# A change to a kernel

A Trainium2 kernel in raw Bass. Each change is traced through the code before it is run; then its result is given, and at the end why.

## The inputs

The reference program's inputs, by name, type and shape:

~~~text
x: float32 [3125, 128]
src: int32 [53125]
dst: int32 [53125]
L0_gnn_Mw: float32 [3, 128, 256]
L0_gnn_Mb: float32 [3, 128]
L0_gnn_Uw: float32 [3, 128, 1664]
L0_gnn_Ub: float32 [3, 128]
L0_gnn_bn_g: float32 [3, 128]
L0_gnn_bn_b: float32 [3, 128]
L0_gnn_mix_w: float32 [3, 128, 128]
L0_gnn_mix_b: float32 [3, 128]
L0_gnn_ln_g: float32 [3, 128]
L0_gnn_ln_b: float32 [3, 128]
~~~

## The kernel

This version passes the check below. Parts that the changes do not touch are left out, as marked.

~~~python
import math
import concourse.bass as bass
from concourse import mybir
from contextlib import ExitStack
FP32 = mybir.dt.float32
BF16 = mybir.dt.bfloat16
I32 = mybir.dt.int32
ALU = mybir.AluOpType
ACT = mybir.ActivationFunctionType
AX = mybir.AxisListType
P = 128
class Signal:
    def __init__(self, sem, per_layer, before=0):
        self.sem, self.per_layer, self.before = sem, per_layer, before
    def at(self, layer, k):
        return layer * self.per_layer + (self.before + k)
class Chain:
    def __init__(self, eng, sem):
        self.eng, self.sem, self.n = eng, sem, 0
    def step(self, ins):
        ins.then_inc(self.sem, 1)
        self.n += 1
    def wait(self):
        self.eng.wait_ge(self.sem, self.n)
    def restart(self):
        if self.n:
            self.wait()
            self.eng.sem_clear(self.sem)
            self.n = 0
def slot_plan(n_nodes, n_edges, n_tiles):
    mean = (n_edges - n_nodes) / n_nodes
    tail, law, beyond = 1.0, math.exp(-mean), []
    for k in range(4 * int(mean) + 64):
        tail -= law
        beyond.append(n_nodes * max(tail, 0.0))
        law *= mean / (k + 1)
    plan = []
    for t in range(n_tiles):
        most = 0.05 if t == 0 else P * t
        plan.append(next(k for k, b in enumerate(beyond) if b <= most))
    return [max(k, 8) for k in plan[::-1]], beyond
def ranks_over(beyond, n_nodes, k):
    if k >= len(beyond):
        return 0
    return math.ceil(beyond[k] + 2 * math.sqrt(beyond[k] * (1 - beyond[k] / n_nodes)))
def build(nc, x, src, dst, w_p, b_p, w_q, w_h, w_u, w_mix, v_cols, out):
    N, D = x.shape
    L = w_mix.shape[0]
    E = src.shape[0]
    T = -(-N // P)
    NP = T * P
    LAST = N - (T - 1) * P
    PADS = NP - N
    EP, EC = 125, E // 125
    HC = 25
    HCH = EC // HC
    PLAN, BEYOND = slot_plan(N, E, T)
    KW = PLAN[T - 1]
    LENT = PLAN[0]
    PLAN[T - 1] = KW - LENT
    assert PADS and PLAN[T - 1] > 0
    FEW = P - 16
    SHARED = {}
# ... lines 64 to 67 left out
    OWN_K = PLAN[T - 1]
# ... lines 69 to 90 left out
    NOV = -(-filled // P)
    OWN = {}
# ... lines 93 to 99 left out
    NL = T - 1 + len(SHARED[T - 1])
    STRIDE = 8
    WL = KW + STRIDE
    NW = -(-(E // STRIDE + 1) // 16) * 16
    RW = D + KW + 4
    NODE, DEG, ARCS, START = (KW + i for i in range(4))
    BATCHES = [(0, 7), (7, 13), (13, 19), (19, T)]
    SP_LEN = STRIDE * (NW - 1) + WL
    BINS = 64
    BB = BINS // 4
    GW = 4
    GROUPS, own_slots, shared_slots = [], [], []
    TOP_SHARED = len(SHARED[T - 1])
    EARLY = {6 + 2 * i: (lo, min(lo + GW, TOP_SHARED)) for i, lo in enumerate(range(0, TOP_SHARED, GW))}
    PLAN_T = PLAN[:T - 1] + [OWN_K]
    AT = range(T - 11, T - 3)
    WIDE = range(T - 7, T - 3)
    assert all(PLAN_T[t] - 1 >= (18 if t in WIDE else 16) for t in AT)
    for a in (0, 1, 2, 3):
        own_slots.append(4)
        shared_slots.append(range(0))
        GROUPS.append((AT[a % 2 * 4], -2, a // 2, 4))
    for t in range(T):
        k0 = 2 if t in AT else 0
        full, rest = divmod(PLAN_T[t] - k0, GW)
        sizes = [GW] + [rest] * (rest > 0) + [GW] * (full - 1)
        if t == T - 1:
            full, rest = divmod(PLAN_T[t] - 3, GW)
            sizes = [GW] * full + [rest] * (rest > 0) + [1] * 3
        left, s0 = len(SHARED[t]) if t in SHARED and t < T - 1 else 0, 0
        for j, nk in enumerate(sizes):
            sh = 0 if t < T - 1 and j == 0 else min(left, nk)
            own_slots.append(nk - sh)
            shared_slots.append(range(s0, s0 + sh))
# ... lines 134 to 138 left out
        if t in EARLY:
            lo, hi = EARLY[t]
            own_slots.append(0)
            shared_slots.append(range(lo, hi))
            GROUPS.append((T - 1, -1, 0, hi - lo))
    NG = len(GROUPS)
    R = 14
    W = 2 * D + 1
    slot_before, slot_total = [], [0] * R
    kept_to = [sum(k > 0 for k in own_slots[:n + 1]) for n in range(NG)]
    for n in range(NG):
        slot_total[n % R] += 16 * own_slots[n]
        slot_before.append(slot_total[n % R])
    tile_groups = [[n for n, g in enumerate(GROUPS) if g[0] == t and g[1] >= 0] for t in range(T)]
    early_groups = [n for n, g in enumerate(GROUPS) if g[1] == -1]
    AHEAD = [n for n, g in enumerate(GROUPS) if g[1] == -2]
    END = {tile_groups[t][-1]: t for t in range(T)}
    CLOSE = {tile_groups[t][-1]: t for t in range(T - 1)}
    CH = [(max(c - 4, 0), min(4, c)) for c in range(T, 0, -4)]
    NC = len(CH)
    chunk_of = {t: c for c, (t0, nt) in enumerate(CH) for t in range(t0, t0 + nt)}
    tiles_done = [sum(nt for _, nt in CH[:c]) for c in range(NC)]
    INV_N = 1.0 / N
    BN_EPS, LN_EPS, STD_EPS, SLOPE, DELTA = 1e-5, 1e-5, 1e-30, 0.01, 4.0
    ctx = ExitStack()
    with ctx:
        def sb(name, shape, dt=FP32):
            return ctx.enter_context(nc.sbuf_tensor(name, shape, dt))
        def sem(name):
            return ctx.enter_context(nc.semaphore(name))
        src_pad = nc.dram_tensor("src_pad", [SP_LEN], I32).ap()
        windows = nc.dram_tensor("windows", [NW, WL], I32).ap()
        rank_dram = nc.dram_tensor("rows_by_rank", [NP, RW], FP32).ap()
        p0_table = nc.dram_tensor("p_by_node", [NP, W], FP32).ap()
        p_table = nc.dram_tensor("p_by_rank", [NP, 2 * D], FP32).ap()
        wide = sb("wide_ident", [P, LAST + P])
        ident, shift = wide[:, LAST:], wide[:, 0:P]
        ones_d = sb("ones_d", [P, P])
        centre = sb("centre", [P, P])
# ... lines 178 to 216 left out
        G = sb("G", [P, R, GW, W])
        G_flat = G[:, :, :, :].rearrange("p r k f -> p (r k f)")
        def carver(flat, size):
            taken = [0]
            def carve(n):
                at = taken[0]
                taken[0] += n
                assert taken[0] <= size
                return flat[:, at:at + n]
            return carve
# ... lines 227 to 279 left out
        least_of = sb("least_of", [P, 4])
        least_t = sb("least_t", [4, 1])
# ... lines 282 to 294 left out
        ps = ctx.enter_context(nc.psum_tensor("ps", [P, 8, 512], FP32))
# ... lines 296 to 307 left out
        def transfers(n):
            t = GROUPS[n][0]
            return 16 * sum(len(OWN[t, s]) + sum(p[:2] == (t, s) for p in PARTS) for s in shared_slots[n])
# ... lines 311 to 363 left out
        s_sorted = sem("first_slots_sorted")
        s_leastT = sem("least_ranks_turned")
        s_least = sem("least_ranks_known")
        s_leastR = sem("least_ranks_in_a_row")
        s_need = sem("chunks_needed")
# ... lines 369 to 378 left out
        agg_copied = Signal(sem("aggregates_copied"), T)
# ... lines 380 to 416 left out
        def rows_out(c):
            return 16 * sum(CH[i][1] for i in range(c % 2, c + 1, 2))
        block = ctx.enter_context(nc.Block())
        def hot(t):
            return slice(t * P, (t + 1) * P)
        def cols(c):
            t0, nt = CH[c]
            return slice(t0 * P, (t0 + nt) * P)
        def over_bins(ap):
            return ap.rearrange("p (q f) -> p q f", q=4)
        @block.sync
        def _(sp):
# ... lines 429 to 448 left out
            by_rank = rank_dram[:, D:RW].bitcast(I32)
            sp.dma_start(index[:, 1:T, :], by_rank[P:NP, :].rearrange("(t p) f -> p t f", p=P)).then_inc(s_infor, 16)
            sp.dma_start(index[0:PADS, 0, 0:LENT], by_rank[NP - PADS:NP, OWN_K:OWN_K + LENT]).then_inc(s_infor, 16)
            sp.dma_start(index[0:PADS, 0, LENT:], by_rank[0:PADS, LENT:]).then_inc(s_infor, 16)
            sp.dma_start(index[PADS:P, 0, :], by_rank[PADS:P, :]).then_inc(s_infor, 16)
            sp.dma_start(x_r[:, :, :], rank_dram[:, 0:D].rearrange("(t p) d -> p t d", p=P)).then_inc(s_xr, 16)
            def of_layer(w, l):
                return w[l]
            def update_weights(l):
                sp.dma_start(w_u_sb[:, :, :], of_layer(w_u, l)).then_inc(s_wu, 16)
                sp.dma_start(w_q_sb[:, :], of_layer(w_q, l)).then_inc(s_wu, 16)
                sp.dma_start(w_h_sb[:, :], of_layer(w_h, l)).then_inc(s_wu, 16)
            def mix_weights(l):
                sp.dma_start(w_mix_sb[:, :], of_layer(w_mix, l)).then_inc(s_wa, 16)
                sp.dma_start(v_sb[:, :], of_layer(v_cols, l)).then_inc(s_wa, 16)
# ... lines 464 to 512 left out
        def _(pool):
# ... lines 514 to 532 left out
            for t in range(T - 1):
                g.memset(plan_sb[:, t:t + 1], float(PLAN[t]))
            g.memset(plan_sb[:, T - 1:T], float(KW)).then_inc(s_plan, 1)
            pool.wait_ge(s_plan, 1)
            for t, slots in SHARED.items():
# ... lines 538 to 599 left out
            def gather(l):
                if l:
                    pool.wait_ge(s_need, 1)
                    needs = [pool.value_load(need_i[0:1, l - 1, a:a + 1], min_val=p_stored.at(l - 1, 16),
                                             max_val=p_stored.at(l - 1, 16 * NC)) for a in range(len(AHEAD))]
# ... lines 605 to 647 left out
        def _(pe):
            mm = nc.tensor.matmul
            cnt = ps[:, 0, 0:T]
            def count(b, first, last):
                for c in range(HC):
                    ins = mm(cnt, hot_lo[:, b, :, c], hot_hi[:, b, :, c],
                             start=first and c == 0, stop=last and c == HC - 1)
                return ins
# ... lines 656 to 700 left out
            pe.wait_ge(s_idx, 1)
            nc.tensor.transpose(ps[0:T, 4, 0:P], small[:, 3, :], ident[:, :]).then_inc(s_gT, 1)
            pe.wait_ge(s_most, 1)
            nc.tensor.transpose(ps[0:1, 5, 0:T], extra_t[:, :], ident[0:T, 0:T]).then_inc(s_mostT, 1)
            def project(l, c):
                t0, nt = CH[c]
                if c == 0:
                    pe.wait_ge(s_wc, 32 * (l + 2))
                pe.wait_ge(h_ready.sem, h_ready.at(l, c + 1))
                if c >= 2:
                    pe.wait_ge(p_added.sem, p_added.at(l, c - 1))
                for i in range(nt):
                    ins = mm(ps[:, 4 + c % 2, i * D:(i + 1) * D], hT[:, hot(t0 + i)], w_p_sb[:, :],
                             start=True, stop=True)
                ins.then_inc(p_ps.sem, 1)
# ... lines 716 to 727 left out
            def own_weights(l):
                pe.wait_ge(w_summed.sem, w_summed.at(l, 1))
                mm(ps[:, 5, 0:3 * D], w_q_sb[:, :], w_sum[:, :], start=True, stop=True).then_inc(w_turned.sem, 1)
            def weight_sums(l):
                pe.wait_ge(s_wc, 32 * (l + 2))
                pe.wait_ge(w_ready.sem, w_ready.at(l, 1))
                mm(ps[:, 5, 0:D], ones_d[:, :], w_p_sb[:, :], start=True, stop=True).then_inc(p_shift.sem, 1)
            def lend(l):
                if l < L - 1:
                    pe.wait_ge(p_low.sem, p_low.at(l, 1))
                pe.wait_ge(lent_sums.sem, lent_sums.at(l, 1))
                mm(ps[:, 5, 0:2 * D], shift[0:PADS, :], base[0:PADS, 0, S1:S2 + 1, :].rearrange("p a d -> p (a d)"),
                   start=True, stop=True)
                pe.wait_ge(lent_extremes.sem, lent_extremes.at(l, 1))
                for i, own in ((2, TOP), (3, LOW)):
                    mm(ps[:, 5, i * D:(i + 1) * D], shift[0:PADS, :], base[0:PADS, 0, own, :],
                       start=True, stop=False)
                    ins = mm(ps[:, 5, i * D:(i + 1) * D], ident[0:LAST, :], base[0:LAST, T - 1, own, :],
                             start=False, stop=True)
                ins.then_inc(lent_moved.sem, 1)
            def update_last(l):
                t, z = T - 1, ps[:, 4, 0:3 * D]
                parts = (ps[:, 2, 0:2 * D], ps[:, 0, 0:2 * D])
                pe.wait_ge(base_ready.sem, base_ready.at(l, NC))
                pe.wait_ge(u_ready.sem, u_ready.at(l, t))
                mm(z, hT[:, hot(t)], w_own[:, :], start=True, stop=False)
                pe.wait_ge(agg_copied.sem, agg_copied.at(l, t))
                pe.wait_ge(low_ready.sem, low_ready.at(l, t + 1))
                for i in range(2):
                    ins = nc.tensor.transpose(parts[0][:, i * D:(i + 1) * D],
                                              agg[:, t % 2, i * D:(i + 1) * D], ident[:, :])
                ins.then_inc(half_turned.sem, 1)
                pe.wait_ge(std_ready.sem, std_ready.at(l, t + 1))
                for i in range(2):
                    ins = nc.tensor.transpose(parts[1][:, i * D:(i + 1) * D],
                                              agg[:, t % 2, (2 + i) * D:(3 + i) * D], ident[:, :])
                ins.then_inc(agg_turned.sem, 1)
                pe.wait_ge(half_copied.sem, half_copied.at(l, 1))
                for i in range(4):
                    if i == 2:
                        pe.wait_ge(agg_copied.sem, agg_copied.at(l, t + 1))
                    ins = mm(z, aggT[:, t % 2, i * D:(i + 1) * D], w_u_sb[:, i, :], start=False, stop=i == 3)
                ins.then_inc(z_done.sem, 1)
            def turn(l, t):
                pe.wait_ge(std_ready.sem, std_ready.at(l, t + 1))
                pe.wait_ge(low_ready.sem, low_ready.at(l, t + 1))
                if t >= 1:
                    pe.wait_ge(agg_copied.sem, agg_copied.at(l, t))
                for i in range(4):
                    ins = nc.tensor.transpose(ps[:, 2, i * D:(i + 1) * D],
                                              agg[:, t % 2, i * D:(i + 1) * D], ident[:, :])
                ins.then_inc(agg_turned.sem, 1)
            def update(l, t):
                z = ps[:, 4, 0:3 * D]
                if t == 0:
                    pe.wait_ge(w_ready.sem, w_ready.at(l, 1))
                if t == 0 or chunk_of[t] < chunk_of[t - 1]:
                    pe.wait_ge(base_ready.sem, base_ready.at(l, NC - chunk_of[t]))
                if t >= 1:
                    pe.wait_ge(u_ready.sem, u_ready.at(l, t))
                mm(z, hT[:, hot(t)], w_own[:, :], start=True, stop=False)
                pe.wait_ge(agg_copied.sem, agg_copied.at(l, t + 1))
                for i in range(4):
                    ins = mm(z, aggT[:, t % 2, i * D:(i + 1) * D], w_u_sb[:, i, :], start=False, stop=i == 3)
                ins.then_inc(z_done.sem, 1)
            def turn_update(l, t):
                pe.wait_ge(u_ready.sem, u_ready.at(l, t + 1))
                if t >= 1:
                    pe.wait_ge(u_copied.sem, u_copied.at(l, t))
                nc.tensor.transpose(ps[:, 7, 0:D], u_sb[:, t % 2, :], ident[:, :]).then_inc(u_turned.sem, 1)
            def stage_a(l):
                own_weights(l)
                for t in range(T):
                    if t == 0 and l < L - 1:
                        weight_sums(l)
                    if l == 0 and t == AT[-1] + 1:
                        pe.wait_ge(s_sorted, 1)
                        nc.tensor.transpose(ps[0:4, 7, D:D + P], least_of[:, :], ident[:, :]).then_inc(s_leastT, 1)
                    if l == 0 and t == AT[-1] + 2:
                        pe.wait_ge(s_least, 1)
                        nc.tensor.transpose(ps[0:1, 7, D + P:D + P + 4], least_t[:, :],
                                            ident[0:4, 0:4]).then_inc(s_leastR, 1)
                    if t == T - 1:
                        update_last(l)
                    else:
                        turn(l, t)
                        update(l, t)
                    turn_update(l, t)
                    if t == 1:
                        lend(l)
            def mix(l, c):
                w = CH[c][1] * D
                if c >= 1:
                    pe.wait_ge(biased.sem, biased.at(l, c))
                mm(ps[:, 0, 0:w], w_mix_bn[:, :], uT[:, cols(c)], start=True, stop=True).then_inc(mixed.sem, 1)
            def variances(l, c):
                w = CH[c][1] * D
                pe.wait_ge(csq.sem, csq.at(l, c + 1))
                if c >= 1:
                    pe.wait_ge(ln_log.sem, ln_log.at(l, c))
                mm(ps[:, 1, 0:w], ones_d[:, :], cb[:, 1, c % 2, 0:w], start=True, stop=True).then_inc(var_ps.sem, 1)
            def centre_rows(l, c):
                w = CH[c][1] * D
                if c >= 2:
                    pe.wait_ge(normed.sem, normed.at(l, c - 1))
                mm(ps[:, 2 + c % 2, 0:w], centre[:, :], hT[:, cols(c)], start=True, stop=False)
                pe.wait_ge(leaked.sem, leaked.at(l, c + 1))
                mm(ps[:, 2 + c % 2, 0:w], centre[:, :], cb[:, 0, c % 2, 0:w], start=False,
                   stop=True).then_inc(centred.sem, 1)
            def add_input(l, c):
                t0, nt = CH[c]
                y = ps[:, 6 + c % 2, 0:nt * D]
                if c == 0:
                    pe.wait_ge(bias_ready.sem, bias_ready.at(l, 1))
                if c >= 2:
                    pe.wait_ge(f_done, tiles_done[c - 1])
                mm(y, ident[:, :], x_r[:, t0:t0 + nt, :].rearrange("p t d -> p (t d)"), start=True, stop=False)
                pe.wait_ge(h_ready.sem, h_ready.at(l, c + 1))
                for i in range(nt):
                    ins = mm(y[:, i * D:(i + 1) * D], hT[:, hot(t0 + i)], ident[:, :], start=False, stop=i == nt - 1)
                ins.then_inc(f_turned, 1)
            def stage_b(l, next_layer):
# ... lines 850 to 868 left out
        def _(act):
# ... lines 870 to 881 left out
            def project(l, c):
                t0, nt = CH[c]
                act.wait_ge(p_added.sem, p_added.at(l, c + 1))
                f(base[:, t0:t0 + nt, SQR, :], base[:, t0:t0 + nt, TOP, :], ACT.Square).then_inc(p_copied.sem, 1)
# ... lines 886 to 894 left out
            def bases(l):
                act.wait_ge(p_copied.sem, p_copied.at(l, 0))
                for c, (t0, nt) in reversed(list(enumerate(CH))):
                    if l:
                        f(hT[:, cols(c)], hT[:, cols(c)], ACT.Identity, bias=neg_one[:, 0:1])
                    f(base[:, t0:t0 + nt, LOW, :], base[:, t0:t0 + nt, TOP, :], ACT.Copy)
                    for t in range(t0, t0 + nt):
                        ins = f(base[:, t, S1:S2 + 1, :], base[:, t, TOP:SQR + 1, :], ACT.Copy,
                                scale=self_w[:, t:t + 1])
                    ins.then_inc(base_ready.sem, 1)
            def keep_ranks(l, n):
                t, _, k0, _ = GROUPS[n]
                nk = own_slots[n]
                if n == tile_groups[2][0]:
                    act.wait_ge(shared_in.sem, shared_in.at(l, 16 * NOV))
                    f(shared_index[:, :, 0], shared[:, :, 2 * D], ACT.Copy).then_inc(s_skept, 1)
                if nk == 0:
                    return
                act.wait_ge(gathered[n % R].sem, gathered[n % R].at(l, slot_before[n]))
                kept = index[:, t:t + nk, k0] if n in AHEAD else index[:, t, k0:k0 + nk]
                f(kept, G[:, n % R, 0:nk, 2 * D], ACT.Copy).then_inc(rank_kept.sem, 1)
            def begin(l, t):
                n = tile_groups[t][0]
                act.wait_ge(gathered[n % R].sem, gathered[n % R].at(l, slot_before[n]))
                if n in brought:
                    act.wait_ge(brought[n].sem, brought[n].at(l, transfers(n)))
                if t:
                    act.wait_ge(low_ready.sem, low_ready.at(l, t))
                f(run, G[:, n % R, :, 0:2 * D], ACT.Copy)
                f(top, G[:, n % R, :, 0:D], ACT.Copy)
                f(low, G[:, n % R, :, 0:D], ACT.Copy).then_inc(begun.sem, 1)
            def square_mean(l, t):
                act.wait_ge(summed.sem, summed.at(l, t + 1))
                if t >= 2:
                    act.wait_ge(var_ready.sem, var_ready.at(l, t - 1))
                f(msq[:, t % 2, :], tot[:, t % 2, 0:D], ACT.Square, scale=rdeg[:, t:t + 1]).then_inc(mean_sq.sem, 1)
                if t == 0:
                    f(base[0:PADS, 0, S1:S2 + 1, :], tot[0:PADS, 0, :].rearrange("p (a d) -> p a d", d=D),
                      ACT.Copy).then_inc(lent_sums.sem, 1)
            def deviation(l, t):
                act.wait_ge(var_ready.sem, var_ready.at(l, t + 1))
                f(agg[:, t % 2, 2 * D:3 * D], agg[:, t % 2, 3 * D:4 * D], ACT.Sqrt,
                  bias=eps_std[:, 0:1]).then_inc(std_ready.sem, 1)
            def copy_turned(l, t):
                if t >= 2:
                    act.wait_ge(z_done.sem, z_done.at(l, t - 1))
                if t == T - 1:
                    act.wait_ge(half_turned.sem, half_turned.at(l, 1))
                    f(aggT[:, t % 2, 0:2 * D], ps[:, 2, 0:2 * D], ACT.Copy).then_inc(half_copied.sem, 1)
                    act.wait_ge(agg_turned.sem, agg_turned.at(l, t + 1))
                    f(aggT[:, t % 2, 2 * D:4 * D], ps[:, 0, 0:2 * D], ACT.Copy).then_inc(agg_copied.sem, 1)
                    return
                act.wait_ge(agg_turned.sem, agg_turned.at(l, t + 1))
                f(aggT[:, t % 2, :], ps[:, 2, :], ACT.Copy).then_inc(agg_copied.sem, 1)
            def copy_product(l, t):
                act.wait_ge(z_done.sem, z_done.at(l, t + 1))
                if t >= 2:
                    act.wait_ge(u_turned.sem, u_turned.at(l, t - 1))
                f(u_sb[:, t % 2, :], ps[:, 4, 0:D], ACT.Copy).then_inc(z_copied.sem, 1)
            def copy_update(l, t):
                if t == 0:
                    act.wait_ge(s_wa, 32 * (l + 1))
                act.wait_ge(u_turned.sem, u_turned.at(l, t + 1))
                f(uT[:, hot(t)], ps[:, 7, 0:D], ACT.Identity, bias=v_sb[:, 5:6]).then_inc(u_copied.sem, 1)
            def stage_a(l):
                bases(l)
                for n in range(NG + 3):
                    if l == 0 and n < NG:
                        keep_ranks(l, n)
                    if n < NG and GROUPS[n][1] == 0 and GROUPS[n][0] < T - 1:
                        begin(l, GROUPS[n][0])
                    if n - 1 in END:
                        copy_product(l, END[n - 1])
                    if n - 3 in END:
                        copy_update(l, END[n - 3])
                    if n in END:
                        square_mean(l, END[n])
                        deviation(l, END[n])
                        copy_turned(l, END[n])
            def add_bias(l, c):
                w = CH[c][1] * D
                act.wait_ge(mixed.sem, mixed.at(l, c + 1))
                if c >= 2:
                    act.wait_ge(centred.sem, centred.at(l, c - 1))
                f(cb[:, 0, c % 2, 0:w], ps[:, 0, 0:w], ACT.Identity, bias=mix_bias[:, 0:1]).then_inc(biased.sem, 1)
            def square_centred(l, c):
                w = CH[c][1] * D
                act.wait_ge(centred.sem, centred.at(l, c + 1))
                if c >= 2:
                    act.wait_ge(normed.sem, normed.at(l, c - 1))
                f(cb[:, 1, c % 2, 0:w], ps[:, 2 + c % 2, 0:w], ACT.Square).then_inc(csq.sem, 1)
            def inverse_deviation(l, c):
                w = CH[c][1] * D
                act.wait_ge(var_ps.sem, var_ps.at(l, c + 1))
                f(cb[:, 1, c % 2, 0:w], ps[:, 1, 0:w], ACT.Ln, bias=eps_ln[:, 0:1]).then_inc(ln_log.sem, 1)
                act.wait_ge(ln_log.sem, ln_log.at(l, c + 1))
                f(cb[:, 1, c % 2, 0:w], cb[:, 1, c % 2, 0:w], ACT.Exp, scale=-0.5).then_inc(ln_sd.sem, 1)
            def exponential(l, c):
                w = CH[c][1] * D
                act.wait_ge(negpart.sem, negpart.at(l, c + 1))
                f(cb[:, 2, c % 2, 0:w], cb[:, 2, c % 2, 0:w], ACT.Exp).then_inc(expd.sem, 1)
            def final_deviation(c):
                nt = CH[c][1]
                act.wait_ge(f_var, c + 1)
                f(fsd[:, 0, c % 2, 0:nt], fmv[:, c % 2, 0:nt, 1], ACT.Ln, bias=eps_ln[:, 0:1]).then_inc(f_log, 1)
                act.wait_ge(f_log, c + 1)
                f(fsd[:, 0, c % 2, 0:nt], fsd[:, 0, c % 2, 0:nt], ACT.Exp, scale=-0.5).then_inc(f_sd, 1)
            def final_norm(c):
                act.wait_ge(f_shift, c + 1)
                if c >= 2:
                    act.wait_ge(f_out[c % 2], rows_out(c - 2))
                for i in range(CH[c][1]):
                    f(o_sb[:, c % 2, i * D:(i + 1) * D], ps[:, 6 + c % 2, i * D:(i + 1) * D], ACT.Identity,
                      scale=fsd[:, 0, c % 2, i:i + 1], bias=fsd[:, 1, c % 2, i:i + 1]).then_inc(f_done, 1)
# ... lines 1009 to 1034 left out
        def _(dve):
            v = nc.vector
            ch = Chain(dve, s_dch)
            TT, TS, STT = v.tensor_tensor, v.tensor_scalar, v.scalar_tensor_tensor
# ... lines 1039 to 1046 left out
            def hots(b, at):
                lo = digit_b[:, 0:1, bass.ds(at, HC)]
                hi = digit_b[:, 1:2, bass.ds(at, HC)]
                TT(hot_lo[:, b, :, :], digits[0:EP, :, :], lo.to_broadcast([EP, P, HC]), ALU.is_equal)
                TT(hot_hi[:, b, :, :], digits[0:EP, 0:T, :], hi.to_broadcast([EP, T, HC]),
                   ALU.is_equal).then_inc(s_digits, 1)
# ... lines 1053 to 1077 left out
            ch.wait()
            TS(row_i[:, :], start_i[:, :], 3, None, ALU.logical_shift_right).then_inc(s_row, 1)
            TT(hot_bin[:, :, :], digits[:, 0:BINS, :],
               key_b[:, :].rearrange("p (a t) -> p a t", a=1).to_broadcast([P, BINS, T]),
# ... lines 1082 to 1107 left out
            def win(i, t0, t1, w, o=0):
                return win_f[:, i, :].rearrange("p (t k) -> p t k", k=WL)[:, t0:t1, o:o + w]
            def per_node(ap, t0, t1, w):
                return ap[:, t0:t1].rearrange("p (t a) -> p t a", a=1).to_broadcast([P, t1 - t0, w])
# ... lines 1112 to 1174 left out
            dve.wait_ge(s_gT, 1)
            v.tensor_reduce(extra_t[:, :], ps[0:T, 4, 0:P], AX.X, ALU.max).then_inc(s_most, 1)
            dve.wait_ge(s_mostT, 1)
            ch.step(v.memset(small[0:1, 1, :], 1.0))
# ... lines 1179 to 1190 left out
            def project(l, c):
                t0, nt = CH[c]
                if c == 0:
                    dve.wait_ge(s_wc, 32 * (l + 2))
                dve.wait_ge(p_ps.sem, p_ps.at(l, c + 1))
                TT(base[:, t0:t0 + nt, TOP, :], ps[:, 4 + c % 2, 0:nt * D].rearrange("p (t d) -> p t d", d=D),
                   (b_p_low if l >= 0 else b_p_sb)[:, :].rearrange("p (t d) -> p t d", t=1).to_broadcast([P, nt, D]),
                   ALU.add).then_inc(p_added.sem, 1)
# ... lines 1199 to 1205 left out
            def accumulate(l, n):
# ... lines 1207 to 1224 left out
                TT(top[:, 0:nk, :], top[:, 0:nk, :], here, ALU.max)
                TT(low[:, 0:nk, :], low[:, 0:nk, :], here, ALU.min).then_inc(dve_used.sem, 2 if j == 1 else 1)
                if j == 1:
                    own_rows(l, n)
            def take_ahead(l, n):
# ... lines 1230 to 1241 left out
                TT(most, most, here, ALU.max)
                TT(least, least, here, ALU.min).then_inc(dve_used.sem, 1)
            def order_slots():
                dve.wait_ge(rank_kept.sem, rank_kept.at(0, kept_to[tile_groups[AT[-1]][-1]]))
                A, B = sort_a, sort_b
                wide = slice(WIDE[0] - AT[0], WIDE[-1] + 1 - AT[0])
                plain, extra = index[:, AT[0]:AT[-1] + 1, 0:16], index[:, WIDE[0]:WIDE[-1] + 1, 16:18]
                ch.step(v.tensor_copy(A[:, :, 0:16], plain))
                ch.step(v.tensor_copy(A[:, wide, 16:18], extra))
                ch.wait()
                def apart(x, y, above, below):
                    ch.step(TT(above, x, y, ALU.max))
                    ch.step(TT(below, x, y, ALU.min))
                    ch.wait()
                for i in range(2):
                    apart(A[:, wide, i:i + 2], A[:, wide, 16:18], B[:, wide, 0:2], A[:, wide, 16:18])
                    ch.step(v.tensor_copy(A[:, wide, i:i + 2], B[:, wide, 0:2]))
                    ch.wait()
                    if i == 0:
                        apart(A[:, :, 0:8], A[:, :, 8:16], B[:, :, 0:8], A[:, :, 8:16])
                        apart(B[:, :, 0:4], B[:, :, 4:8], A[:, :, 0:4], A[:, :, 4:8])
                        apart(A[:, :, 0:2], A[:, :, 2:4], B[:, :, 0:2], A[:, :, 2:4])
                        apart(B[:, :, 0:1], B[:, :, 1:2], A[:, :, 0:1], A[:, :, 1:2])
                apart(A[:, :, 2:9], A[:, :, 9:16], B[:, :, 0:7], A[:, :, 9:16])
                ch.step(v.tensor_copy(A[:, :, 2:9], B[:, :, 0:7]))
                ch.wait()
                apart(A[:, :, 1:5], A[:, :, 5:9], B[:, :, 0:4], A[:, :, 5:9])
                apart(B[:, :, 0:2], B[:, :, 2:4], A[:, :, 1:3], A[:, :, 3:5])
                apart(A[:, :, 1:2], A[:, :, 2:3], B[:, :, 0:1], A[:, :, 2:3])
                ch.step(v.tensor_copy(A[:, :, 1:2], B[:, :, 0:1]))
                ch.wait()
                for i in range(2):
                    ch.step(v.tensor_reduce(least_of[:, 2 * i:2 * i + 2],
                                            A[:, :, i].rearrange("p (h t) -> p h t", h=2), AX.X, ALU.min))
                ch.step(v.tensor_copy(plain, A[:, :, 0:16]))
                ch.step(v.tensor_copy(extra, A[:, wide, 16:18]))
                ch.wait()
                dve.sem_inc(s_sorted, 1)
            def least_ranks():
                dve.wait_ge(s_leastT, 1)
                v.tensor_reduce(least_t[:, :], ps[0:4, 7, D:D + P], AX.X, ALU.min).then_inc(s_least, 1)
            def chunks_needed():
                a, b, c = (need_f[:, i, :] for i in range(3))
                dve.wait_ge(s_leastR, 1)
                ch.step(TS(a, ps[0:1, 7, D + P:D + P + 4], -1.0, float(NP - 1), ALU.mult, ALU.add))
                ch.wait()
                ch.step(v.tensor_copy(need_i[:, 0, :], a))
                ch.wait()
                ch.step(TS(need_i[:, 1, :], need_i[:, 0, :], 9, None, ALU.logical_shift_right))
                ch.wait()
                ch.step(v.tensor_copy(a, need_i[:, 1, :]))
                ch.wait()
                ch.step(TS(b, a, NC - 2.5, 32.0, ALU.is_gt, ALU.mult))
                ch.step(TS(c, a, 16.0, 16.0, ALU.mult, ALU.add))
                ch.wait()
                ch.step(TT(b, b, c, ALU.add))
                ch.wait()
                ch.step(TS(a, b, 16.0 * NC, None, ALU.min))
                ch.wait()
                ch.step(TS(b, a, 16.0 * NC, None, ALU.add))
                ch.step(v.tensor_copy(need_i[:, 0, :], a))
                ch.wait()
                ch.step(v.tensor_copy(need_i[:, 1, :], b))
                ch.wait()
                dve.sem_inc(s_need, 1)
            def take_singly(l, n):
                t, j, _, nk = GROUPS[n]
                sums, most, least = ps[:, 5, 0:2 * D], ps[:, 5, 2 * D:3 * D], ps[:, 5, 3 * D:4 * D]
                into = sums, most, least
                if n == early_groups[0]:
                    sums, most, least = (base[:, t, S1:S2 + 1, :].rearrange("p a d -> p (a d)"),
                                         base[:, t, TOP, :], base[:, t, LOW, :])
                if n in END:
                    dve.wait_ge(agg_turned.sem, agg_turned.at(l, t - 1))
                    dve.wait_ge(var_ready.sem, var_ready.at(l, t - 1))
                    into = tot[:, t % 2, :], agg[:, t % 2, 0:D], agg[:, t % 2, D:2 * D]
                if n in brought:
                    dve.wait_ge(brought[n].sem, brought[n].at(l, transfers(n)))
                else:
                    dve.wait_ge(gathered[n % R].sem, gathered[n % R].at(l, slot_before[n]))
                for i in range(nk):
                    row = G[:, n % R, i, 0:2 * D]
                    add = TT(into[0], sums, row, ALU.add)
                    if n in END:
                        add.then_inc(summed.sem, 1)
                        TT(into[1], most, row[:, 0:D], ALU.max).then_inc(dve_used.sem, 1)
                        TT(into[2], least, row[:, 0:D], ALU.min).then_inc(low_ready.sem, 1)
                        return
                    ch.step(add)
# ... lines 1331 to 1339 left out
            def own_rows(l, n):
                t = GROUPS[n][0]
                if t == 0 or chunk_of[t] < chunk_of[t - 1]:
                    dve.wait_ge(base_ready.sem, base_ready.at(l, NC - chunk_of[t]))
                dve.wait_ge(dve_used.sem, dve_used.at(l, n + 1))
                ch.step(TT(run[:, 0, :], run[:, 0, :], base[:, t, S1:S2 + 1, :].rearrange("p a d -> p (a d)"), ALU.add))
                if t:
                    ch.step(TT(top[:, 0, :], top[:, 0, :], base[:, t, TOP, :], ALU.max))
                    ch.step(TT(low[:, 0, :], low[:, 0, :], base[:, t, LOW, :], ALU.min))
                ch.wait()
            def borrow(l):
                dve.wait_ge(base_ready.sem, base_ready.at(l, NC))
                dve.wait_ge(lent_moved.sem, lent_moved.at(l, 1))
                if l == 0:
                    dve.wait_ge(s_firstp, 16 * NC)
                rows = base[:, T - 1, S1:S2 + 1, :].rearrange("p a d -> p (a d)")
                ch.step(TT(rows, rows, ps[:, 5, 0:2 * D], ALU.add))
                for i, own, op in ((2, TOP, ALU.max), (3, LOW, ALU.min)):
                    rows = base[:, T - 1, own, :]
                    ch.step(TT(rows, rows, ps[:, 5, i * D:(i + 1) * D], op))
                ch.wait()
            def own_weights(l):
                dve.wait_ge(s_wu, 48 * (l + 1))
                TT(w_sum[:, :], w_u_sb[:, 0, :], w_u_sb[:, 1, :], ALU.add).then_inc(w_summed.sem, 1)
                dve.wait_ge(w_turned.sem, w_turned.at(l, 1))
                v.tensor_copy(w_own[:, D:3 * D], ps[:, 5, D:3 * D])
                TT(w_own[:, 0:D], ps[:, 5, 0:D], w_h_sb[:, :], ALU.add).then_inc(w_ready.sem, 1)
# ... lines 1367 to 1369 left out
                def of_tile(ap, t):
                    return ap[:, bass.ds(t, 1)]
                def of_base(i, k, t):
                    return base[:, bass.ds(t, 1), i:i + k, :].rearrange("p a k d -> p (a k d)")
# ... lines 1374 to 1418 left out
            def close(l, n):
                t = GROUPS[n][0]
                whole, ends = n in END, n in END and t > 0
                dve.wait_ge(dve_used.sem, dve_used.at(l, n + 1))
                if t >= 2:
                    dve.wait_ge(agg_turned.sem, agg_turned.at(l, t - 1))
                    dve.wait_ge(var_ready.sem, var_ready.at(l, t - 1))
                sums = v.tensor_reduce(tot[:, t % 2, :], run.rearrange("p k f -> p f k"), AX.X, ALU.add)
                sums.then_inc(summed.sem, 1) if whole else ch.step(sums)
                most = v.tensor_reduce(agg[:, t % 2, 0:D], top.rearrange("p k d -> p d k"), AX.X, ALU.max)
                ch.step(most)
                least = v.tensor_reduce(agg[:, t % 2, D:2 * D], low.rearrange("p k d -> p d k"), AX.X, ALU.min)
                least.then_inc(low_ready.sem, 1) if ends else ch.step(least)
                if not ends:
                    ch.wait()
                if t == 0:
                    lend(l)
            def lend(l):
                most, least = agg[:, 0, 0:D], agg[:, 0, D:2 * D]
                v.tensor_copy(base[0:PADS, 0, TOP, :], most[0:PADS, :])
                v.tensor_copy(base[0:PADS, 0, LOW, :], least[0:PADS, :]).then_inc(lent_extremes.sem, 1)
                dve.wait_ge(lent_extremes.sem, lent_extremes.at(l, 1))
                TT(most, most, base[:, 0, TOP, :], ALU.max)
                TT(least, least, base[:, 0, LOW, :], ALU.min).then_inc(low_ready.sem, 1)
            def variance(l, t):
                dve.wait_ge(mean_sq.sem, mean_sq.at(l, t + 1))
                ch.step(STT(var[:, t % 2, :], tot[:, t % 2, D:2 * D], rdeg[:, t:t + 1], msq[:, t % 2, :],
                            ALU.mult, ALU.subtract))
                ch.wait()
                TS(agg[:, t % 2, 3 * D:4 * D], var[:, t % 2, :], 0.0, None, ALU.max).then_inc(var_ready.sem, 1)
            def combine(l, t):
                U, z = u_sb[:, t % 2, :], ps[:, 4, :]
                dve.wait_ge(z_copied.sem, z_copied.at(l, t + 1))
                ch.step(STT(U, z[:, D:2 * D], amp[:, t:t + 1], U, ALU.mult, ALU.add))
                ch.wait()
                STT(U, z[:, 2 * D:3 * D], att[:, t:t + 1], U, ALU.mult, ALU.add).then_inc(u_ready.sem, 1)
            def statistics(l, t):
                dve.wait_ge(u_copied.sem, u_copied.at(l, t + 1))
                n = PADS if t == 0 else 0
                ch.step(v.bn_stats(bstats[:, t, :], uT[:, t * P + n:(t + 1) * P]))
            def stage_a(l):
                own_weights(l)
                if l:
                    dve.wait_ge(p_stored.sem, p_stored.at(l - 1, 16 * NC))
                dve.sem_inc(s_dturn, 1)
                extras(l)
                dve.sem_inc(extras_done.sem, 1)
                for n in range(NG + 3):
                    if n == 2 and l < L - 1:
                        dve.wait_ge(p_shift.sem, p_shift.at(l, 1))
                        STT(b_p_low[:, :], ps[:, 5, 0:D], -float(D), b_p_sb[:, :],
                            ALU.mult, ALU.add).then_inc(p_low.sem, 1)
                    if n < NG:
                        accumulate(l, n)
                        if n in CLOSE:
                            close(l, n)
                        if n in END:
                            variance(l, END[n])
                    if n - 2 in END:
                        combine(l, END[n - 2])
                    if n - 3 in END:
                        statistics(l, END[n - 3])
                        if END[n - 3] == 2:
                            borrow(l)
                        if l == 0 and END[n - 3] == AT[-1]:
                            order_slots()
                        if l == 0 and END[n - 3] == AT[-1] + 1:
                            least_ranks()
                        if l == 0 and END[n - 3] == AT[-1] + 2:
                            chunks_needed()
                ch.wait()
                v.bn_aggr(mv[:, 0:2], bstats[:, :, :].rearrange("p t s -> p (t s)")).then_inc(bn_var.sem, 1)
                dve.wait_ge(s_wa, 32 * (l + 1))
                ch.step(TS(beta_up[:, :], v_sb[:, 4:5], 1.0, None, ALU.add))
                dve.wait_ge(bn_sd.sem, bn_sd.at(l, 1))
                TS(w_mix_bn[:, :], w_mix_sb[:, :], v_sb[:, 0:1], mv[:, 5:6], ALU.mult, ALU.mult)\
                    .then_inc(bn_scaled.sem, 1)
                ch.step(STT(mv[:, 7:8], mv[:, 5:6], mv[:, 0:1], v_sb[:, 0:1], ALU.mult, ALU.mult))
                ch.wait()
                TT(mv[:, 6:7], v_sb[:, 1:2], mv[:, 7:8], ALU.subtract).then_inc(bn_ready.sem, 1)
                dve.wait_ge(bias_ps.sem, bias_ps.at(l, 1))
                TT(mix_bias[:, :], ps[:, 7, 0:1], v_sb[:, 2:3], ALU.add).then_inc(bias_ready.sem, 1)
            def leak(l, c):
                t_c = cb[:, 0, c % 2, 0:CH[c][1] * D]
                dve.wait_ge(biased.sem, biased.at(l, c + 1))
                STT(t_c, t_c, SLOPE, t_c, ALU.mult, ALU.max).then_inc(leaked.sem, 1)
            def norm(l, c):
                w = CH[c][1] * D
                dve.wait_ge(ln_sd.sem, ln_sd.at(l, c + 1))
                STT(hT[:, cols(c)], ps[:, 2 + c % 2, 0:w], v_sb[:, 3:4], cb[:, 1, c % 2, 0:w],
                    ALU.mult, ALU.mult).then_inc(normed.sem, 1)
                dve.wait_ge(normed.sem, normed.at(l, c + 1))
                TS(cb[:, 2, c % 2, 0:w], hT[:, cols(c)], v_sb[:, 4:5], 0.0, ALU.add, ALU.min)\
                    .then_inc(negpart.sem, 1)
            def elu_plus_one(l, c):
                w = CH[c][1] * D
                dve.wait_ge(expd.sem, expd.at(l, c + 1))
                STT(hT[:, cols(c)], hT[:, cols(c)], beta_up[:, 0:1], cb[:, 2, c % 2, 0:w], ALU.add, ALU.max)\
                    .then_inc(h_ready.sem, 1)
            def final_statistics(c):
                nt = CH[c][1]
                dve.wait_ge(f_turned, c + 1)
                for i in range(nt):
                    ch.step(v.bn_stats(fstats[:, i, :], ps[:, 6 + c % 2, i * D:(i + 1) * D]))
                ch.wait()
                for i in range(nt):
                    ch.step(v.bn_aggr(fmv[:, c % 2, i, :], fstats[:, i, :]))
                ch.wait()
                dve.sem_inc(f_var, 1)
            def final_shift(c):
                nt = CH[c][1]
                dve.wait_ge(f_sd, c + 1)
                STT(fsd[:, 1, c % 2, 0:nt], fmv[:, c % 2, 0:nt, 0], -1.0, fsd[:, 0, c % 2, 0:nt],
                    ALU.mult, ALU.mult).then_inc(f_shift, 1)
            def stage_b(l, next_layer):
                for s in range(NC + 3):
# ... lines 1535 to 1550 left out
def kernel(x, src, dst, L0_gnn_Mw, L0_gnn_Mb, L0_gnn_Uw, L0_gnn_Ub, L0_gnn_bn_g, L0_gnn_bn_b,
# ... lines 1552 to 1556 left out
    L, D = Mw.shape[0], Mw.shape[1]
# ... lines 1558 to 1566 left out
    args = [nc.dram_tensor(f"in_{k}", a.shape, mybir.dt.from_np(a.dtype), kind="ExternalInput").ap()
            for k, a in arrays.items()]
    out = nc.dram_tensor("out_h", arrays["x"].shape, FP32, kind="ExternalOutput").ap()
# ... lines 1570 to 1573 left out
~~~

## The check

Each version is built for the chip and then run in the instruction-level simulator with its race detector on. The run must end, and the outputs must be finite and agree with the reference within bounds. A version can fail by a data race, a semaphore race, a deadlock, NaN or inf, wrong values, a read of memory that it has not written, or a refusal by the build. The simulator fills memory that was never written with NaN and refuses most reads of bytes that still belong to an earlier tile.

## Change 1, to the kernel above

~~~diff
--- before.py
+++ after.py
@@ -154,6 +154,7 @@
     AHEAD = [n for n, g in enumerate(GROUPS) if g[1] == -2]
     END = {tile_groups[t][-1]: t for t in range(T)}
     CLOSE = {tile_groups[t][-1]: t for t in range(T - 1)}
+    FAR = T - 4
     CH = [(max(c - 4, 0), min(4, c)) for c in range(T, 0, -4)]
     NC = len(CH)
     chunk_of = {t: c for c, (t0, nt) in enumerate(CH) for t in range(t0, t0 + nt)}
@@ -800,19 +801,23 @@
                 for t in range(T):
                     if t == 0 and l < L - 1:
                         weight_sums(l)
-                    if l == 0 and t == AT[-1] + 1:
-                        pe.wait_ge(s_sorted, 1)
-                        nc.tensor.transpose(ps[0:4, 7, D:D + P], least_of[:, :], ident[:, :]).then_inc(s_leastT, 1)
-                    if l == 0 and t == AT[-1] + 2:
-                        pe.wait_ge(s_least, 1)
-                        nc.tensor.transpose(ps[0:1, 7, D + P:D + P + 4], least_t[:, :],
-                                            ident[0:4, 0:4]).then_inc(s_leastR, 1)
-                    if t == T - 1:
-                        update_last(l)
-                    else:
+                    if t <= FAR:
+                        turn(l, t)
+                        if t >= 1:
+                            update(l, t - 1)
+                        if t >= 2:
+                            turn_update(l, t - 2)
+                        if t == FAR:
+                            turn_update(l, t - 1)
+                            update(l, t)
+                            turn_update(l, t)
+                    elif t < T - 1:
                         turn(l, t)
                         update(l, t)
-                    turn_update(l, t)
+                        turn_update(l, t)
+                    else:
+                        update_last(l)
+                        turn_update(l, t)
                     if t == 1:
                         lend(l)
             def mix(l, c):
@@ -963,14 +968,32 @@
                         keep_ranks(l, n)
                     if n < NG and GROUPS[n][1] == 0 and GROUPS[n][0] < T - 1:
                         begin(l, GROUPS[n][0])
-                    if n - 1 in END:
+                    if n - 1 in END and END[n - 1] <= FAR:
+                        copy_turned(l, END[n - 1])
+                    if n + 1 in END and END[n + 1] <= FAR:
+                        if END[n + 1] >= 2:
+                            copy_product(l, END[n + 1] - 2)
+                        if END[n + 1] >= 3:
+                            copy_update(l, END[n + 1] - 3)
+                    if n - 1 in END and END[n - 1] == FAR:
+                        copy_update(l, FAR - 2)
+                    if n - 2 in END and END[n - 2] == FAR:
+                        copy_product(l, FAR - 1)
+                    if n - 3 in END and END[n - 3] == FAR:
+                        copy_update(l, FAR - 1)
+                    if n - 4 in END and END[n - 4] == FAR:
+                        copy_product(l, FAR)
+                    if n - 5 in END and END[n - 5] == FAR:
+                        copy_update(l, FAR)
+                    if n - 1 in END and END[n - 1] > FAR:
                         copy_product(l, END[n - 1])
-                    if n - 3 in END:
+                    if n - 3 in END and END[n - 3] > FAR:
                         copy_update(l, END[n - 3])
                     if n in END:
                         square_mean(l, END[n])
                         deviation(l, END[n])
-                        copy_turned(l, END[n])
+                        if END[n] > FAR:
+                            copy_turned(l, END[n])
             def add_bias(l, c):
                 w = CH[c][1] * D
                 act.wait_ge(mixed.sem, mixed.at(l, c + 1))
@@ -1474,10 +1497,25 @@
                             close(l, n)
                         if n in END:
                             variance(l, END[n])
-                    if n - 2 in END:
+                    if n in END and END[n] <= FAR:
+                        if END[n] >= 2:
+                            combine(l, END[n] - 2)
+                        if END[n] >= 3:
+                            statistics(l, END[n] - 3)
+                    if n - 1 in END and END[n - 1] == FAR:
+                        statistics(l, FAR - 2)
+                    if n - 2 in END and END[n - 2] == FAR:
+                        combine(l, FAR - 1)
+                    if n - 4 in END and END[n - 4] == FAR:
+                        statistics(l, FAR - 1)
+                        combine(l, FAR)
+                    if n - 5 in END and END[n - 5] == FAR:
+                        statistics(l, FAR)
+                    if n - 2 in END and END[n - 2] > FAR:
                         combine(l, END[n - 2])
+                    if n - 3 in END and END[n - 3] > FAR:
+                        statistics(l, END[n - 3])
                     if n - 3 in END:
-                        statistics(l, END[n - 3])
                         if END[n - 3] == 2:
                             borrow(l)
                         if l == 0 and END[n - 3] == AT[-1]:
~~~

### Trace

1. The diff, hunk by hunk.
   - Hunk 1 adds the constant `FAR = T - 4`. No memory is touched.
   - Hunk 2 (TensorE `stage_a`) removes two guarded transposes into PSUM bank 7 with `s_sorted`, `s_leastT`, `s_least`, `s_leastR`. For `t <= FAR` it reorders `turn`, `update`, `turn_update` (banks 2, 4, 7).
   - Hunk 3 (ScalarE `stage_a`) moves `copy_turned`, `copy_product` and `copy_update` for tiles up to `FAR`. It touches `aggT`, `u_sb`, `uT`, `agg_copied`, `z_copied`, `u_copied`.
   - Hunk 4 (VectorE `stage_a`) moves `combine` and `statistics` for tiles up to `FAR`. It touches `u_sb`, `bstats`, `u_ready`.
   - The calls `borrow`, `order_slots`, `least_ranks` and `chunks_needed` stay under `if n - 3 in END`.

2. `FAR` against `AT`. `AT = range(T - 11, T - 3)`, so `AT[-1]` is T-4, the same tile as `FAR`. The new name is defined in `build` before any engine body reads it.

3. TensorE order by hand.
   - t=0: `turn(0)`.
   - t=1: `turn(1)`, `update(0)`, then `lend`.
   - t=2: `turn(2)`, `update(1)`, `turn_update(0)`.
   - A middle t: `turn(t)`, `update(t-1)`, `turn_update(t-2)`.
   - t=FAR: `turn(FAR)`, `update(FAR-1)`, `turn_update(FAR-2)`, `turn_update(FAR-1)`, `update(FAR)`, `turn_update(FAR)`.

   Every tile gets each call once, in ascending order, so the values of `agg_turned`, `z_done` and `u_turned` keep their meaning.

4. Does `turn(t)` overwrite bank 2 while ScalarE reads it? `turn` waits `agg_copied.at(l, t)`, the copy of tile t-1. That copy now sits at n = end(t-1)+1. It waits `agg_turned.at(l, t)`, from `turn(t-1)`, and `z_done.at(l, t-2)`, from `update(t-3)`, which TensorE issues in trip t-2. The `aggT` slot is therefore free and no cycle forms.

5. Is bank 4 safe? `update(t-1)` waits `u_ready.at(l, t-1)`, the end of `combine(t-2)`. `combine(t-2)` runs at n = end(t) on VectorE and waits `z_copied.at(l, t-1)`, from `copy_product(t-2)` at ScalarE's n = end(t)-1. That one waits `z_done.at(l, t-1)`, from `update(t-2)` in TensorE trip t-1. Trip t-1 starts with `turn(t-1)`, which needs `std_ready.at(l, t)`, given at end(t-1). Each step looks backward in time, and the two readers of bank 4 follow each other through `z_copied`.

6. Are bank 7 and `u_sb` safe? `turn_update(t-2)` waits `u_ready.at(l, t-1)` and `u_copied.at(l, t-2)`. The latter comes from `copy_update(t-3)` at ScalarE's end(t)-1, which waits `turn_update(t-3)` of trip t-1. `copy_product(t)` waits `u_turned.at(l, t-1)`, the transpose of tile t-2, before it reuses slot t%2. These waits close the slot question.

7. Does `lend` come too early, now ahead of `update(1)`? It still waits `p_low`, `lent_sums` and `lent_extremes`. `update(0)` ahead of it waits `w_ready`, so VectorE has finished reading bank 5 for the own weights. ScalarE issues `bases` before the `lent_sums` copy, and its queue is strict FIFO. `borrow`, at end(2)+3, waits `lent_moved`, now reached sooner. No new conflict shows.

8. The tail at `FAR`.
   - ScalarE: end+1 `copy_turned(FAR)` and `copy_update(FAR-2)`; end+2 `copy_product(FAR-1)`; end+3 `copy_update(FAR-1)`; end+4 `copy_product(FAR)`; end+5 `copy_update(FAR)`.
   - VectorE: end+1 `statistics(FAR-2)`; end+2 `combine(FAR-1)`; end+4 `statistics(FAR-1)` and `combine(FAR)`; end+5 `statistics(FAR)`.

   Could tile T-3 end sooner? The assert gives `PLAN_T[T-4] >= 19`, and the plan rises with t, so tile T-3 has at least 19 slots: 4, 3, 4, 4, 4, five groups. Its end is at least end(FAR)+5. At that trip ScalarE does `copy_update(FAR)` before `square_mean(T-3)`. `copy_update(FAR)` needs `turn_update(FAR)`, which needs `combine(FAR)` from VectorE's end+4, before the `variance(T-3)` that waits for `mean_sq`. The tail has no cycle.

9. The removed TensorE block. The lines gone are `pe.wait_ge(s_sorted, 1)` with `.then_inc(s_leastT, 1)`, and `pe.wait_ge(s_least, 1)` with `.then_inc(s_leastR, 1)`. Are they put back? No added line of the diff names `least_of`, `least_t`, `s_leastT` or `s_leastR`. No other printed line increments either of those two semaphores.

10. Are the waits removed too? VectorE still holds `if l == 0 and END[n - 3] == AT[-1] + 1: least_ranks()`, unchanged after the hunk. `least_ranks` begins with `dve.wait_ge(s_leastT, 1)`. In layer 0, at n = end(T-3)+3, END[n-3] is T-3 = AT[-1]+1, so the call is made. `s_leastT` starts at 0 and the printed program has no producer. VectorE's wait never passes. `chunks_needed` would meet the same with `dve.wait_ge(s_leastR, 1)`.

11. What stops behind it? VectorE makes no further `accumulate`, so tile T-2 or T-1 is never closed. TensorE stays in `update_last` or before, ScalarE waits on `summed`, and Pool's `gather` for layer 1 waits `s_need`, which only `chunks_needed` raises. The Trainium skill's page on debugging hangs names an unsatisfiable semaphore wait as a usual cause of a hang at kernel level; this is that case.

12. Could a left-out line supply the increment? `accumulate`, `extras`, `gather`, `kernel`, `shared_rows`, `stage_b`, `take_ahead` and `take_singly` are partly left out, but the diff edits none of them. The printed TensorE producers were single increments matched to single waits at value 1. TensorE's `stage_b` runs after `stage_a`, too late to free a VectorE that the last tiles depend on.

13. Weighing. The reordering in steps 3 to 8 holds together, and no race was found ahead of the hang. The lost transposes leave VectorE waiting in layer 0 on every schedule. The forecast is a hang at `dve.wait_ge(s_leastT, 1)`.

Verdict before the run: it deadlocks (chance of passing: 3 in 100).

### Result

The version deadlocked.

~~~text
DeadlockException: Deadlock detected!
simulate(): machine quiescent with 6 timeline(s) still parked — deadlock:
  The program has branches, so an instruction said to be still to come may never run.
  Core 0: DVE is stuck at I-10477 (TensorReduce, kernel.py:1305): least_ranks_turned (Sem191) is 0 and must be >= 1. Nothing found on this core adds to it.
  Core 0: PE is stuck at I-5733 (EventSemaphore, just before kernel.py:778): deviation_ready (Sem203) is 23 and must be >= 24. ACT I-7683 (Activation, kernel.py:941) would add 1, but comes 2 instructions after I-7680, where ACT is stuck; 51 more instructions would add to it.
  Core 0: PL is stuck at I-2118 (TensorLoad, kernel.py:604): chunks_needed (Sem194) is 0 and must be >= 1. DVE I-10584 (EventSemaphore, just before kernel.py:1347) would add 1, but comes 72 instructions after I-10477, where DVE is stuck.
  Core 0: SP is stuck at I-222 (DMACopy, kernel.py:459): update_products (Sem206) is 23 and must be >= 25. PE I-5744 (Matmult, kernel.py:792) would add 1, but comes 9 instructions after I-5733, where PE is stuck; 51 more instructions would add to it.
  Core 0: ACT is stuck at I-7680 (EventSemaphore, just before kernel.py:935): tiles_summed (Sem196) is 23 and must be >= 24. DVE I-10496 (TensorReduce, kernel.py:1449) would add 1, but comes 14 instructions after I-10477, where DVE is stuck; 51 more instructions would add to it.
~~~

## Trying a fix

Steps 9 and 10 found it: DVE waits at `least_ranks_turned` (Sem191), 0 against 1, with nothing adding. Both transposes must return. Since `statistics(FAR)` now follows `order_slots`, `s_sorted` no longer covers `copy_update(FAR)` reading bank 7, so PE also needs `u_copied.at(l, t)`.

~~~diff
--- before.py
+++ after.py
@@ -802,4 +802,12 @@
                     if t == 0 and l < L - 1:
                         weight_sums(l)
+                    if l == 0 and t == AT[-1] + 1:
+                        pe.wait_ge(s_sorted, 1)
+                        pe.wait_ge(u_copied.sem, u_copied.at(l, t))
+                        nc.tensor.transpose(ps[0:4, 7, D:D + P], least_of[:, :], ident[:, :]).then_inc(s_leastT, 1)
+                    if l == 0 and t == AT[-1] + 2:
+                        pe.wait_ge(s_least, 1)
+                        nc.tensor.transpose(ps[0:1, 7, D + P:D + P + 4], least_t[:, :],
+                                            ident[0:4, 0:4]).then_inc(s_leastR, 1)
                     if t <= FAR:
                         turn(l, t)
~~~

Both semaphores regain their producers, so `least_ranks` and `chunks_needed` can pass and Pool gets `s_need`. The added wait needs `copy_update(FAR)`, which ScalarE issues before `square_mean(T - 3)` and which depends only on earlier TensorE work, so no cycle forms. The second transpose is still covered by `statistics(T - 3)` ahead of `least_ranks`. The remaining risk is a fault in the last tiles, stage B or later layers, which the hang kept from running. Chance of passing: 88 in 100.

The patched version passed the check.

The run confirms that both semaphores have producers again and that the program ends with right outputs; the patched version was not run on a chip. The patch cures the fault and gives up nothing of the reordering. The patch was not run without the `u_copied` wait, so no run proves its need; by the printed code nothing else orders `copy_update(FAR)`, which reads bank 7, before the first transpose, which writes that bank. The forecast says `copy_update(FAR)` "depends only on earlier TensorE work", but it also rests on VectorE's `combine(FAR)`, through `turn_update(FAR)`.

## Why change 1 failed

The rule, that a wait needs a reachable increment, follows from code and message. Before the change, TensorE's two guarded transposes met the VectorE waits, and `order_slots` came after `statistics` of the same tile, which kept bank 7 free of that tile's copy. A chip would hang too: the Trainium skill's debugging page lists unsatisfiable semaphore waits as a cause of hangs (not run there).

The trace in hindsight. The forecast was right. Steps 9 and 10 decided it, and they hold. Step 11 left open at which tile TensorE and ScalarE stop. The message settles it: ScalarE stands at the 24th tile's `summed` wait and TensorE at the 24th `std_ready`, likely in `turn`; Pool waits on `s_need`, as predicted. Step 12 dismissed the left-out lines because the diff does not edit them, and the message's "Nothing found on this core adds to it" confirms that. Steps 3 to 8 on the reordering agree with a run that got through 23 tiles, but that run does not test the last two tiles or later layers; the patched version, which keeps the reordering, does.

To carry over. When a reordering of an engine's loop deletes guarded blocks, list each semaphore increment in them and find whether a wait for it remains that no other increment can satisfy. If the block is put back, check that its old waits still cover every reader of the memory it writes, and that the waiting calls still come before work that depends on it.
